# A change to a kernel

A Trainium2 kernel in raw Bass. Each change is traced through the code before it is run; then its result is given, and at the end why.

## The inputs

From the reference program:

~~~python
kernel_name = 'mk_flamingo_gated_d1_seqx_r4_ab7b42'
~~~

The reference program's inputs, by name, type and shape:

~~~text
x: float32 [4, 512, 1024]
ctx_4096: float32 [4, 64, 1024]
mask_BxSxS2_ff0: float32 [4, 512, 64]
g_xattn: float32 [1]
g_ffn: float32 [1]
L0_xattn_wq: float32 [1024, 4096]
L0_xattn_wk: float32 [1024, 1024]
L0_xattn_wv: float32 [1024, 1024]
L0_xattn_wo: float32 [4096, 1024]
L0_ffn_weight: float32 [1024, 1024]
L0_ffn_bias: float32 [1024]
L0_ffn_gate_w: float32 [8, 1024]
L0_ffn_in_channel_scale: float32 [8, 1024]
L0_ffn_out_channel_scale: float32 [8, 1024]
~~~

## The kernel

This version passes the check below. Parts that the changes do not touch are left out, as marked.

~~~python
from contextlib import ExitStack
import concourse.bass as bass
import numpy as np
from concourse import mybir
ALU = mybir.AluOpType
ACT = mybir.ActivationFunctionType
AX = mybir.AxisListType
F32 = mybir.dt.float32
F32R = mybir.dt.float32r
P = 128
B, S, D = 4, 512, 1024
SK = 64
HQ, HKV, DK = 32, 8, 128
E = 8
EPS = 1e-5
T = B * S
KT = D // P
HP = HQ // 2
HALF = DK // 2
TT = S // P
CTX = B * SK
GP = HKV // 2
NLN = T // P
PB = 2
NQ = 4
QW = D // NQ
BT = 256
# ... lines 28 to 33 stand in the diff
        return
    eng.wait_ge(semaphore, count)
def three(pe, out, hi, lo, rhs_hi, rhs_lo, first, last, **kw):
    pe.matmul(out, hi, rhs_hi, start=first, stop=False, **kw)
    pe.matmul(out, hi, rhs_lo, start=False, stop=False, **kw)
    return pe.matmul(out, lo, rhs_hi, start=False, stop=last, **kw)
def prepare(nc, a, scratch, x_hi, x_lo, w_raw, w_hi, w_lo, ident):
# ... lines 41 to 44 left out
    with ExitStack() as ctx:
        def sb(name, shape, dt=F32):
            return ctx.enter_context(nc.sbuf_tensor(name, shape, dt))
        def sem(name):
            return ctx.enter_context(nc.semaphore(name))
# ... lines 50 to 100 left out
        def half(h):
            return slice(h * KH, (h + 1) * KH)
        @block.sync
        def _(sp):
# ... lines 105 to 113 left out
            for h in range(2):
                src = a["ctx_t"].rearrange("(k p) t -> p k t", p=P)[:, half(h)]
                sp.dma_start(ctx_raw[:, half(h)], src).then_inc(ctx_in[h], 16)
# ... lines 117 to 155 left out
        def _(act):
            def split_unit(n):
                act.wait_ge(w_in[n % 4], 16 * (n // 4 + 1))
                for h in range(2):
                    wait(act, kv_done, 2 * (n - 2) + h + 1)
                    nc.scalar.copy(w_hi[:, n % 2, half(h)], raw(n)[:, half(h)]).then_inc(w_hi_ready, 1)
# ... lines 162 to 166 left out
            def value_high(g):
                act.wait_ge(kv_done, 2 * (g + HKV) + 2)
                wait(act, v_stored[g % 2], 32 * (g // 2))
                nc.scalar.copy(v_hi[:, g % 2], kv_ps[g % 4][:, 0:CTX]).then_inc(v_hi_ready, 1)
# ... lines 171 to 175 left out
            def store_keys(gp):
                act.wait_ge(k_roped, gp + 1)
                for c in range(2):
                    act.dma_start(scratch["keys"][c, gp * P:(gp + 1) * P, :], k_rot[:, 2 * c, :]).then_inc(k_stored, 16)
            def store_values(g):
                act.wait_ge(v_lo_ready, g + 1)
                for c, part in enumerate((v_hi, v_lo)):
                    act.dma_start(scratch["values"][c, g], part[:, g % 2].bitcast(F32)).then_inc(v_stored[g % 2], 16)
            act.dma_start(ident[:], a["ident"]).then_inc(ident_in, 16)
            act.dma_start(cos_k[:], a["cos_k"]).then_inc(tables_in, 16)
            act.dma_start(sin_k[:], a["sin_k"]).then_inc(tables_in, 16)
            for h in range(2):
                act.wait_ge(ctx_in[h], 16)
                nc.scalar.copy(ctx_hi[:, half(h)], ctx_raw[:, half(h)]).then_inc(ctx_hi_ready, 1)
# ... lines 190 to 205 left out
        def _(pool):
            def reciprocal_deviation(i):
# ... lines 208 to 212 left out
                nc.gpsimd.tensor_tensor(mean_rstd[at], mean_var[:, i % 2, 0:1], rstd[at], ALU.mult).then_inc(mean_rstd_ready, 1)
                pool.wait_ge(mean_rstd_ready, i + 1)
                nc.gpsimd.tensor_tensor(shift[at], mean_rstd[at], minus_one[:], ALU.mult).then_inc(shift_ready, 1)
# ... lines 216 to 219 left out
            for n in range(UNITS):
                for h in range(2):
                    pool.wait_ge(w_hi_ready, 2 * n + h + 1)
                    nc.gpsimd.tensor_tensor(w_lo[:, n % 2, half(h)], raw(n)[:, half(h)], w_hi[:, n % 2, half(h)].bitcast(F32),
                                            ALU.subtract).then_inc(w_lo_ready, 1)
# ... lines 225 to 227 left out
        def _(dve):
            def statistics(i):
# ... lines 230 to 237 left out
                nc.vector.tensor_scalar(var_eps[:, i % 2:i % 2 + 1], mean_var[:, i % 2, 1:2], EPS, None,
                                        ALU.add).then_inc(var_ready, 1)
            def rotate(gp):
# ... lines 241 to 243 left out
                nc.vector.tensor_tensor(k_rot[:, 0], k1, cos_k[:], ALU.mult)
                nc.vector.tensor_tensor(k_rot[:, 1], k2, sin_k[:], ALU.mult)
                nc.vector.tensor_tensor(k_rot[:, 2], k2, cos_k[:], ALU.mult)
                nc.vector.tensor_tensor(k_rot[:, 3], k1, sin_k[:], ALU.mult).then_inc(k_read, 1)
                dve.wait_ge(k_read, gp + 1)
                nc.vector.tensor_tensor(k_rot[:, 0], k_rot[:, 0], k_rot[:, 1], ALU.subtract)
                nc.vector.tensor_tensor(k_rot[:, 2], k_rot[:, 2], k_rot[:, 3], ALU.add).then_inc(k_roped, 1)
            def value_low(g):
                dve.wait_ge(v_hi_ready, g + 1)
                wait(dve, v_stored[g % 2], 32 * (g // 2))
                nc.vector.tensor_tensor(v_lo[:, g % 2], kv_ps[g % 4][:, 0:CTX], v_hi[:, g % 2].bitcast(F32),
                                        ALU.subtract).then_inc(v_lo_ready, 1)
            def turned_low(i):
                dve.wait_ge(x_hi_ready, i + 1)
                for j in range(2):
                    at = (slice(None), slice(4 * j, 4 * j + 4), slice(i * P, (i + 1) * P))
                    last = nc.vector.tensor_tensor(x_lo[at], xt_ps[2 * (i % 2) + j][:], x_hi[at].bitcast(F32), ALU.subtract)
                last.then_inc(x_lo_ready, 1)
            statistics(0)
            for h in range(2):
                dve.wait_ge(ctx_hi_ready, h + 1)
                nc.vector.tensor_tensor(ctx_lo[:, half(h)], ctx_raw[:, half(h)], ctx_hi[:, half(h)].bitcast(F32),
                                        ALU.subtract).then_inc(ctx_lo_ready, 1)
# ... lines 267 to 272 left out
                if HKV <= n - 1 < NU:
                    value_low(n - 1 - HKV)
                if n >= 2:
                    turned_low(n - 2)
def load_wo(sp, a, wo_raw, wo_in, q, hp):
    return sp.dma_start(wo_raw[:, hp % WO_BUFS], a["wo"][bass.ds(q, 1), hp].rearrange("o p h n -> p (o h) n")
                        ).then_inc(wo_in[hp % WO_BUFS], 16)
def load_probs(sp, scratch, p_hi, p_lo, p_in, pair, hp):
    for n, part in enumerate((p_hi, p_lo)):
        src = scratch["probs"][n, hp, :, pair * PB * S:(pair + 1) * PB * S]
        sp.dma_start(part[:, hp].bitcast(F32), src).then_inc(p_in[hp], 16)
def attend(nc, a, scratch, x_hi, x_lo, w_raw, w_hi, w_lo, ident, following):
    STEPS_G = 2 * B
    STEPS = HKV * STEPS_G
    with ExitStack() as ctx:
        def sb(name, shape, dt=F32):
            return ctx.enter_context(nc.sbuf_tensor(name, shape, dt))
        def ps(name, shape):
# ... lines 291 to 318 stand in the diff
        w_lo_ready = sem("w_lo_ready")
        key_zeroed = sem("key_zeroed")
        key_in = sem("key_in")
        key_hi_ready = sem("key_hi_ready")
        key_lo_ready = sem("key_lo_ready")
        q_done = sem("q_done")
        prod_ready = sem("prod_ready")
        rot_ready = sem("rot_ready")
# ... lines 327 to 346 stand in the diff
            end = HKV - 1 if peel_last else HKV
            with eng.Fori(1, end) as g:
                for j in range(STEPS_G):
                    slot(g, j, False)
            if peel_last:
                for j in range(STEPS_G):
# ... lines 353 to 355 left out
        def has(g, j, lag):
            if isinstance(g, int):
                return 0 <= g * STEPS_G + j - lag < STEPS
            return True
        @block.sync
        def _(sp):
            def load_w(hp, c):
# ... lines 363 to 373 stand in the diff
                    load_keys(g + 1)
                if last and j == STEPS_G - 1:
                    sp.wait_ge(w_lo_ready, 2 * (HP - 1))
                    for hp in range(WO_BUFS):
                        load_wo(sp, a, following["wo_raw"], following["wo_in"], 0, hp)
                if last and j == STEPS_G:
# ... lines 380 to 386 stand in the diff
                    load_w(hp, 0)
                    load_w(hp, 1)
                if has(g, j, 3):
                    i = (j - 3) % 2
                    hp, b = 2 * g + (j - 3) // B, (j - 3) % B
# ... lines 392 to 403 stand in the diff
        def _(pe):
            def queries(g, j, c, ks):
                b = j % B
                u = STEPS_G * g + j
                hp = 2 * g + j // B
                if b == 0 and ks[0] == 0:
                    wait(pe, w_hi_ready, 2 * (hp - 1) + c + 1)
                    wait(pe, w_lo_ready, 2 * (hp - 1) + c + 1)
                if c == 0 and ks[0] == 0:
                    wait(pe, prod_ready, 2 * u - 2)
                for k in ks:
                    at = (slice(None), k, slice(b * S, (b + 1) * S))
# ... lines 416 to 418 left out
                    last.then_inc(q_done, 1)
            def slot(g, j, last_g):
                u = STEPS_G * g + j
                if has(g, j, 0):
                    queries(g, j, 0, range(KT))
                    queries(g, j, 1, range(KT // 2))
# ... lines 425 to 433 stand in the diff
                        last = three(pe, st_ps[:], key_hi[:, c, b, :], key_lo[:, c, b, :], q_hi[:, c, :], q_lo[:, c, :],
                                     c == 0, c == 1)
# ... lines 436 to 454 stand in the diff
            def split_w(hp, c):
                act.wait_ge(w_in[c], 16 * hp)
                wait(act, q_done, 2 * B * hp - 1 + c)
                nc.scalar.copy(w_hi[:, c], w_raw[:, c]).then_inc(w_hi_ready, 1)
# ... lines 459 to 490 stand in the diff
            def split_w(hp, c):
                pool.wait_ge(w_hi_ready, 2 * (hp - 1) + c + 1)
                nc.gpsimd.tensor_tensor(w_lo[:, c], w_raw[:, c], w_hi[:, c].bitcast(F32), ALU.subtract).then_inc(w_lo_ready, 1)
            def slot(g, j, last):
                u = STEPS_G * g + j
                hp = 2 * g + j // B
# ... lines 497 to 555 stand in the diff
    with ExitStack() as ctx:
        def sb(name, shape, dt=F32):
            return ctx.enter_context(nc.sbuf_tensor(name, shape, dt))
        def ps(name, shape):
            return ctx.enter_context(nc.psum_tensor(name, shape, F32))
        def sem(name):
            return ctx.enter_context(nc.semaphore(name))
        NBUF = WO_BUFS
        VW_AHEAD, WO_AHEAD = 2, 5
        NACC = QW // P * PB
        PAIRS = B // PB
# ... lines 567 to 569 left out
        vw_hi = sb("vw_hi", [P, NBUF, PB, QW], F32R)
        vw_lo = sb("vw_lo", [P, NBUF, PB, QW], F32R)
        attn_sb = ahead["y"][:].rearrange("p (d b) t -> p d b t", b=PB)
        gate = sb("gate_x", [P, 1])
        tanh_gate = sb("tanh_gate_x", [P, 1])
        vw_ps = [ps(f"vw_ps{i}", [P, 2, QW]) for i in range(NBUF)]
        acc_ps = [ps(f"acc_ps{i}", [P, S]) for i in range(NACC)]
        gate_in = sem("gate_x_in")
        gate_ready = sem("gate_x_ready")
        vt_in = [sem(f"vt_in{g}") for g in range(HKV)]
        p_in, wo_in, pt_stored = early["p_in"], early["wo_in"], early["pt_stored"]
# ... lines 581 to 597 left out
        def place(pair, q, hp):
            return (pair * NQ + q) * HP + hp
        @block.sync
        def _(sp):
            def load_values(g):
                for n, part in enumerate((vt_hi, vt_lo)):
                    sp.dma_start(part[:, g].bitcast(F32), scratch["values"][n, g]).then_inc(vt_in[g], 16)
            def replace_probs(hp):
                sp.wait_ge(av_done, place(0, NQ - 1, hp) + 1)
                load_probs(sp, scratch, p_hi, p_lo, p_in, 1, hp)
            def quarter(pair, q, after=()):
                for hp in range(HP):
                    wait(sp, wo_lo_ready, place(pair, q, hp) - NBUF + 1)
                    load_wo(sp, a, wo_raw, wo_in, q, hp)
                    if hp in after:
                        replace_probs(after[hp])
            load_values(0)
            sp.dma_start(gate[:], a["g_xattn"]).then_inc(gate_in, 16)
            for hp in range(HP):
                if hp % 2 == 0 and hp // 2 + 1 < HKV:
# ... lines 618 to 624 stand in the diff
                    sp.wait_ge(wo_lo_ready, hp - NBUF + 1)
                    load_wo(sp, a, wo_raw, wo_in, 0, hp)
            LAG = 8
            with sp.Fori(1, NQ - 1) as q:
                quarter(0, q)
            quarter(0, NQ - 1, after={hp + LAG: hp for hp in range(HP - LAG)})
            quarter(1, 0, after={hp - HP + LAG: hp for hp in range(HP - LAG, HP)})
# ... lines 632 to 634 left out
            sp.dma_start(ahead["attn"][:], attn_block(scratch, 0)).then_inc(ahead["attn_in"], 16)
            for name in ("g_ffn", "row_is_hi", "gate_t"):
                sp.dma_start(ahead[name][:], a[name]).then_inc(ahead["small_in"], 16)
            sp.wait_ge(wo_lo_ready, PAIRS * NQ * HP)
            sp.dma_start(ahead["x"], x_block(a, 0)).then_inc(ahead["x_in"], 16)
        @block.tensor
        def _(pe):
            def values_wo(pair, q, hp):
                n, i, g = place(pair, q, hp), hp % NBUF, hp // 2
                if isinstance(n, int) and n < HP and n % 2 == 0:
# ... lines 645 to 648 left out
                cols = slice(pair * PB * SK, (pair + 1) * PB * SK)
                for h in range(2):
                    last = three(pe, vw_ps[i][:, h, :], vt_hi[:, g, cols], vt_lo[:, g, cols],
                                 wo_hi[:, i, h, :], wo_lo[:, i, h, :], True, True)
                last.then_inc(vw_done, 1)
            def probs_times(pair, q, hp):
                n, i = place(pair, q, hp), hp % NBUF
                pe.wait_ge(vw_hi_ready, n + 1)
                pe.wait_ge(vw_lo_ready, n + 1)
                pe.wait_ge(p_in[hp], 32 * (pair + 1))
                for bank in range(NACC):
                    d, b = bank // PB, bank % PB
                    if hp == 0:
                        wait(pe, acc_read, NACC * (pair * NQ + q - 1) + bank + 1)
                    last = three(pe, acc_ps[bank][:], vw_hi[:, i, b, d * P:(d + 1) * P], vw_lo[:, i, b, d * P:(d + 1) * P],
                                 p_hi[:, hp, b * S:(b + 1) * S], p_lo[:, hp, b * S:(b + 1) * S], hp == 0, hp == HP - 1)
                    if hp == HP - 1 and bank < NACC - 1:
                        last.then_inc(acc_done, 1)
                last.then_inc(av_done, 1)
            def quarter(pair, q, following):
                for hp in range(HP):
                    if hp + VW_AHEAD < HP:
                        values_wo(pair, q, hp + VW_AHEAD)
                    elif following is not None:
                        values_wo(*following, hp + VW_AHEAD - HP)
                    probs_times(pair, q, hp)
# ... lines 675 to 678 left out
        def _(act):
            def split_wo(pair, q, hp):
                n, i = place(pair, q, hp), hp % NBUF
                act.wait_ge(wo_in[i], 16 * ((pair * NQ + q) * (HP // NBUF) + hp // NBUF + 1))
                wait(act, vw_done, n - NBUF + 1)
                nc.scalar.copy(wo_hi[:, i], wo_raw[:, i]).then_inc(wo_hi_ready, 1)
            def split_vw(pair, q, hp):
                n, i = place(pair, q, hp), hp % NBUF
                act.wait_ge(vw_done, n + 1)
                wait(act, av_done, n - NBUF + 1)
                for b in range(PB):
                    for h in range(2):
                        done = nc.scalar.copy(vw_hi[h * SK:(h + 1) * SK, i, b, :], vw_ps[i][b * SK:(b + 1) * SK, h, :])
                done.then_inc(vw_hi_ready, 1)
            def quarter(pair, q, following):
                for hp in range(HP):
                    for ahead, split in ((VW_AHEAD, split_vw), (WO_AHEAD, split_wo)):
                        if hp + ahead < HP:
                            split(pair, q, hp + ahead)
                        elif following is not None:
                            split(*following, hp + ahead - HP)
                wait(act, attn_stored, 16 * (pair * NQ + q))
                for bank in range(NACC):
                    if bank < NACC - 1:
                        act.wait_ge(acc_done, (NACC - 1) * (pair * NQ + q) + bank + 1)
                    else:
                        act.wait_ge(av_done, HP * (pair * NQ + q + 1))
                    nc.scalar.activation(attn_sb[:, bank // PB, bank % PB, :], acc_ps[bank][:], ACT.Copy,
                                         scale=tanh_gate[:, 0:1]).then_inc(acc_read, 1)
                act.wait_ge(acc_read, NACC * (pair * NQ + q + 1))
                dst = scratch["attn"].rearrange("(q d p) t -> q p d t", p=P, d=QW // P)[bass.ds(q, 1), :, :, pair * PB * S:(pair + 1) * PB * S]
                act.dma_start(dst.rearrange("o p d t -> p (o d) t"), attn_sb.rearrange("p d b t -> p d (b t)")).then_inc(attn_stored, 16)
# ... lines 711 to 721 left out
        def _(pool):
            for pair in range(PAIRS):
                with pool.Fori(0, NQ) as q:
                    for hp in range(HP):
                        i = hp % NBUF
                        pool.wait_ge(wo_hi_ready, place(pair, q, hp) + 1)
                        nc.gpsimd.tensor_tensor(wo_lo[:, i], wo_raw[:, i], wo_hi[:, i].bitcast(F32),
                                                ALU.subtract).then_inc(wo_lo_ready, 1)
        @block.vector
        def _(dve):
            for pair in range(PAIRS):
                with dve.Fori(0, NQ) as q:
                    for hp in range(HP):
                        i = hp % NBUF
                        dve.wait_ge(vw_hi_ready, place(pair, q, hp) + 1)
                        for b in range(PB):
                            for h in range(2):
                                at = (slice(h * SK, (h + 1) * SK), i, b)
                                done = nc.vector.tensor_tensor(vw_lo[at], vw_ps[i][b * SK:(b + 1) * SK, h, :],
                                                               vw_hi[at].bitcast(F32), ALU.subtract)
                        done.then_inc(vw_lo_ready, 1)
# ... lines 743 to 746 left out
def feed(nc, a, scratch, ident, out, attn_stored, ahead):
    NT = BT // P
    NC = NT * 2
    HW = D // 2
# ... lines 751 to 753 left out
    with ExitStack() as ctx:
        def sb(name, shape, dt=F32):
            return ctx.enter_context(nc.sbuf_tensor(name, shape, dt))
        def ps(name, shape):
            return ctx.enter_context(nc.psum_tensor(name, shape, F32))
        def sem(name):
            return ctx.enter_context(nc.semaphore(name))
# ... lines 761 to 846 left out
        def has(i, lag):
            return 0 <= i - lag < NB if isinstance(i, int) else True
        @block.sync
        def _(sp):
            def load(i):
                wait(sp, ta_done, i)
                sp.dma_start(attn_in_sb[:], attn_block(scratch, i)).then_inc(attn_in, 16)
                wait(sp, x1_ready, i)
                sp.dma_start(x_in_sb, x_block(a, i)).then_inc(x_in, 16)
            def slot(i, j):
                if has(i, -2):
                    load(i + 2)
                if has(i, 1):
                    for c in range(NC):
                        sp.wait_ge(y_ready, NC * (i - 1) + c + 1)
                        dst = out.rearrange("(i n p) (h w) -> i n h p w", p=P, n=NT, h=2)[bass.ds(i - 1, 1), c // 2, c % 2]
                        sp.dma_start(dst.rearrange("o p w -> (o p) w"), y[:, c]).then_inc(y_stored[c], 16)
# ... lines 864 to 870 left out
            sp.wait_ge(attn_stored, 16 * B // PB * NQ)
# ... lines 872 to 974 left out
        def _(act):
            def copy_out_scales(i, c):
                act.wait_ge(os_done, NC * i + c + 1)
                wait(act, y_part_ready, NC * i + c - 1)
                nc.scalar.copy(out_scale[:, c % 2], o_ps[:]).then_inc(os_copied, 1)
            def normalise(i, j):
                act.wait_ge(shift_ready, i + 1)
                wait(act, tb_done, i)
                for t in range(NT):
                    done = nc.scalar.activation(x1n[:, t], x1[:, j, t], ACT.Identity, bias=shift[:, t:t + 1], scale=rstd[:, t:t + 1])
                done.then_inc(x1n_ready, 1)
            def high(i, j, m):
                act.wait_ge(xs_ready, NW * i + m + 1)
                nc.scalar.copy(xs_hi[:, j, 2 * m:2 * m + 2, :], xs[:, 2 * m:2 * m + 2, :]).then_inc(xs_hi_ready, 1)
# ... lines 989 to 992 left out
            def slot(i, j):
                if has(i, 0):
                    act.wait_ge(tb_done, i + 1)
                    for m in range(NW):
                        done = nc.scalar.copy(x1n_t[:, 2 * m:2 * m + 2, :], wk[m][:].rearrange("p (k t) -> p k t", k=2))
                    done.then_inc(x1n_t_ready, 1)
# ... lines 999 to 1003 left out
                if has(i, 0):
                    act.wait_ge(logits_done, i + 1)
                    wait(act, lt_done, i)
                    nc.scalar.copy(logits_t[:], r_ps[0:E, 0:BT]).then_inc(logits_copied, 1)
                    act.wait_ge(r_shift_ready, i + 1)
                    nc.scalar.activation(r_exp[:], routing[:], ACT.Exp).then_inc(r_exp_ready, 1)
                if has(i, 1):
                    copy_out_scales(i - 1, 1)
                if has(i, 0):
                    act.wait_ge(rt_done, i + 1)
                    wait(act, os_done, NC * (i - 1))
                    nc.scalar.copy(r_stack_t[0:R, j, :], r_ps[0:R, 0:BT]).then_inc(r_stack_t_ready, 1)
# ... lines 1016 to 1041 left out
        def _(pool):
            def add(i, j, c):
# ... lines 1044 to 1047 left out
                nc.gpsimd.tensor_tensor(y[:, c], y_part[:, c % 2], x1b[:, j, t, h * HW:(h + 1) * HW], ALU.add).then_inc(y_ready, 1)
            def slot(i, j):
                if has(i, 0):
                    wait(pool, y_ready, NC * (i - 1))
                    pool.wait_ge(x1_ready, i + 1)
                    nc.gpsimd.tensor_tensor(x1b[:, j], x1[:, j], bias[:].unsqueeze(1).to_broadcast([P, NT, D]), ALU.add).then_inc(x1b_ready, 1)
                if has(i, 1):
                    add(i - 1, 1 - j, 0)
                if has(i, -1):
# ... lines 1057 to 1060 left out
                    nc.gpsimd.tensor_tensor(shift[:], mean_var[:, :, 0], rstd[:], ALU.mult).then_inc(mean_scaled, 1)
                    pool.wait_ge(mean_scaled, i + 2)
                    nc.gpsimd.tensor_tensor(shift[:], shift[:], minus_one[:], ALU.mult).then_inc(shift_ready, 1)
# ... lines 1064 to 1072 left out
            pool.wait_ge(attn_stored, 16 * B // PB * NQ)
# ... lines 1074 to 1080 left out
        def _(dve):
            def scaled(i, c):
# ... lines 1083 to 1085 left out
                nc.vector.tensor_tensor(y_part[:, c % 2], f_ps[c % 2][:], out_scale[:, c % 2], ALU.mult).then_inc(y_part_ready, 1)
            def residual(i, j):
# ... lines 1088 to 1091 left out
                for t in range(NT):
                    for h in range(2):
                        at = (slice(None), t, slice(h * HW, (h + 1) * HW))
                        done = nc.vector.tensor_tensor(x1[:, j][at], wk[2 * t + h][:], x_in_sb[at], ALU.add)
                done.then_inc(x1_ready, 1)
                dve.wait_ge(x1_ready, i + 1)
                for t in range(NT):
                    for h in range(2):
                        done = nc.vector.bn_stats(stats[:, t, h, :], x1[:, j, t, h * HW:(h + 1) * HW])
                done.then_inc(stats_ready, 1)
            def slot(i, j):
# ... lines 1103 to 1108 left out
                if has(i, -1):
                    for t in range(NT):
                        done = nc.vector.bn_aggr(mean_var[:, t, :], stats[:, t])
                    done.then_inc(mean_ready, 1)
                    dve.wait_ge(mean_ready, i + 2)
                    nc.vector.tensor_scalar(var_eps[:], mean_var[:, :, 1], EPS, None, ALU.add).then_inc(var_ready, 1)
                if has(i, 0):
                    logits = r_ps[:, BT:BT + NT * E].rearrange("p (t e) -> p t e", e=E)
                    dve.wait_ge(lt_done, i + 1)
                    nc.vector.tensor_reduce(r_max[:], logits, AX.X, ALU.max).then_inc(r_max_ready, 1)
                    dve.wait_ge(r_max_ready, i + 1)
                    nc.vector.tensor_tensor(routing[:], logits, r_max[:].unsqueeze(2).to_broadcast([P, NT, E]),
                                            ALU.subtract).then_inc(r_shift_ready, 1)
                    dve.wait_ge(r_exp_ready, i + 1)
                    nc.vector.tensor_reduce(r_sum[:], r_exp[:], AX.X, ALU.add).then_inc(r_sum_ready, 1)
# ... lines 1124 to 1126 left out
                    nc.vector.tensor_tensor(routing[:], r_exp[:], r_inv[:].unsqueeze(2).to_broadcast([P, NT, E]),
                                            ALU.mult).then_inc(routing_ready, 1)
                    dve.wait_ge(routing_ready, i + 1)
                    wait(dve, rt_done, i)
                    nc.vector.tensor_copy(r_stack[:, :, 0:2, :], routing[:].unsqueeze(2).to_broadcast([P, NT, 2, E])).then_inc(r_hi_ready, 1)
                    dve.wait_ge(r_hi_ready, i + 1)
                    for n in range(2):
                        done = nc.vector.tensor_tensor(r_stack[:, :, 2 + n, :], routing[:], r_stack[:, :, 0, :].bitcast(F32), ALU.subtract)
                    done.then_inc(r_stack_ready, 1)
                if has(i, 1):
                    scaled(i - 1, 1)
                if has(i, 0):
                    def low(m):
                        dve.wait_ge(xs_hi_ready, NW * i + m + 1)
                        at = (slice(None), slice(2 * m, 2 * m + 2))
                        nc.vector.tensor_tensor(xs_lo[:, j][at], xs[at], xs_hi[:, j][at].bitcast(F32), ALU.subtract).then_inc(xs_lo_ready, 1)
                    dve.wait_ge(is_done, i + 1)
                    wait(dve, xs_lo_ready, NW * i)
                    for m in range(NW):
                        at = (slice(None), slice(2 * m, 2 * m + 2))
                        nc.vector.tensor_tensor(xs[at], wk[m][:].rearrange("p (k t) -> p k t", k=2), x1n_t[at], ALU.mult).then_inc(xs_ready, 1)
# ... lines 1148 to 1153 left out
            def zero():
                nc.vector.memset(zeros[:], 0.0).then_inc(zeroed, 1)
                dve.wait_ge(zeroed, 1)
                for n in range(2):
                    nc.vector.tensor_copy(scale_stack[:, n], zeros[:, 0:1].to_broadcast([P, D]))
                    done = nc.vector.tensor_copy(r_stack_t[:, n], zeros[:, 0:1].to_broadcast([P, BT]))
                done.then_inc(zeroed, 1)
            def stack_scales():
# ... lines 1162 to 1164 left out
                nc.vector.tensor_scalar(scale_raw[:, 1], scale_raw[:, 1], tanh_gate[0:R, 0:1], None, ALU.mult).then_inc(scales_step, 1)
# ... lines 1166 to 1168 left out
                nc.vector.tensor_tensor(scale_lo[:], scale_raw[:], scale_hi[:].bitcast(F32), ALU.subtract).then_inc(scales_step, 1)
                dve.wait_ge(scales_step, 3)
                nc.vector.tensor_scalar(scale_lo[:], scale_lo[:], row_is_hi[:, 1:2], None, ALU.mult).then_inc(scales_step, 1)
                dve.wait_ge(scales_step, 4)
                dve.wait_ge(zeroed, 2)
                nc.vector.scalar_tensor_tensor(out=scale_stack[0:R], in0=scale_hi[:].bitcast(F32), scalar=row_is_hi[:, 0:1], in1=scale_lo[:],
                                               op0=ALU.mult, op1=ALU.add).then_inc(stack_ready, 1)
                dve.wait_ge(bias_in, 16)
                nc.vector.tensor_scalar(bias[:], bias[:], tanh_gate[:, 0:1], None, ALU.mult).then_inc(bias_ready, 1)
# ... lines 1178 to 1188 left out
def build(nc, a, out):
    scratch = {
        "keys": nc.dram_tensor("keys_scratch", (2, HKV * HALF, CTX), F32, kind="Internal").ap(),
        "values": nc.dram_tensor("values_scratch", (2, HKV, P, CTX), F32, kind="Internal").ap(),
        "probs": nc.dram_tensor("probs_scratch", (2, HP, P, T), F32, kind="Internal").ap(),
        "attn": nc.dram_tensor("attn_scratch", (D, T), F32, kind="Internal").ap(),
    }
    with ExitStack() as kept:
        ident = kept.enter_context(nc.sbuf_tensor("ident", [P, P], F32))
        w_raw = kept.enter_context(nc.sbuf_tensor("w_raw", [P, 2, KT, P], F32))
        with ExitStack() as until_feed:
            x_hi, x_lo = (until_feed.enter_context(nc.sbuf_tensor(name, [P, KT, T], F32R, side="right")) for name in ("x_hi", "x_lo"))
            w_hi, w_lo = (until_feed.enter_context(nc.sbuf_tensor(name, [P, 2, KT, P], F32R, side="right")) for name in ("w_hi", "w_lo"))
            prepare(nc, a, scratch, x_hi, x_lo, w_raw, w_hi, w_lo, ident)
            def as_wo(w):
                return w[:].rearrange("p c k n -> p (c k n)").rearrange("p (i h n) -> p i h n", i=WO_BUFS, h=2)
            def as_probs(x):
                return x[:].rearrange("p k (h t) -> p (k h) t", t=PB * S)
            early = {"p_hi": as_probs(x_hi), "p_lo": as_probs(x_lo), "wo_raw": as_wo(w_raw)}
            for name, count in (("p_in", HP), ("wo_in", WO_BUFS), ("pt_stored", 2)):
                early[name] = [kept.enter_context(nc.semaphore(f"{name}{i}")) for i in range(count)]
            attend(nc, a, scratch, x_hi, x_lo, w_raw, w_hi, w_lo, ident, early)
# ... lines 1211 to 1216 left out
            project(nc, a, scratch, early, as_wo(w_hi), as_wo(w_lo), attn_stored, ahead)
        feed(nc, a, scratch, ident, out, attn_stored, ahead)
def constants():
    inv_freq = (np.float32(1.0) / np.float32(10000.0) ** (np.arange(0, DK, 2, dtype=np.float32) / np.float32(DK)))
    angle = np.arange(S, dtype=np.float32)[:, None] * inv_freq.astype(np.float32)[None, :]
    cos = np.concatenate([np.cos(angle).T] * 2, 0).astype(np.float32)
    sin = np.concatenate([np.sin(angle).T] * 2, 0).astype(np.float32)
    scale = np.float32(1.0) / np.sqrt(np.float32(DK))
    row = np.arange(4 * E)
    is_hi = np.stack([row // E % 2 == 0, row // E % 2 == 1], 1).astype(np.float32)
    return {
        "row_is_hi": is_hi,
        "ident": np.eye(P, dtype=np.float32), "cos_q": cos, "sin_q": sin,
        "cos_k": np.tile(cos[:, :SK] * scale, (1, B)), "sin_k": np.tile(sin[:, :SK] * scale, (1, B)),
    }
def laid_out(x, ctx_4096, mask_BxSxS2_ff0, g_xattn, g_ffn, L0_xattn_wq, L0_xattn_wk, L0_xattn_wv, L0_xattn_wo,
             L0_ffn_weight, L0_ffn_bias, L0_ffn_gate_w, L0_ffn_in_channel_scale, L0_ffn_out_channel_scale):
    n = np.asarray
    wk = n(L0_xattn_wk).reshape(KT, P, GP, 2, 2, HALF).transpose(2, 4, 1, 0, 3, 5).reshape(HKV, P, KT, P)
    wv = n(L0_xattn_wv).reshape(KT, P, HKV, P).transpose(2, 1, 0, 3)
# ... lines 1237 to 1243 stand in the diff
        "wo": n(L0_xattn_wo).reshape(HP, 2, P, NQ, QW).transpose(3, 0, 2, 1, 4),
        "weight_t": n(L0_ffn_weight).T,
        "bias": np.broadcast_to(n(L0_ffn_bias), (P, D)),
        "gate_t": n(L0_ffn_gate_w).T.reshape(KT, P, E).transpose(1, 0, 2),
        "scales": np.stack([np.tile(n(s), (4, 1)) for s in (L0_ffn_in_channel_scale, L0_ffn_out_channel_scale)], 1),
    }
def kernel(**inputs):
# ... lines 1251 to 1254 left out
    for name, value in (laid_out(**inputs) | constants()).items():
        value = np.ascontiguousarray(value)
# ... lines 1257 to 1261 left out
    return r.results[0]["out_y"].reshape(_OUT[0])
~~~

## The check

Each version is built for the chip and then run in the instruction-level simulator with its race detector on. The run must end, and the outputs must be finite and agree with the reference within bounds. A version can fail by a data race, a semaphore race, a deadlock, NaN or inf, wrong values, a read of memory that it has not written, or a refusal by the build. The simulator fills memory that was never written with NaN and refuses most reads of bytes that still belong to an earlier tile.

## Change 1, to the kernel above

~~~diff
--- before.py
+++ after.py
@@ -28,6 +28,8 @@
 NB = T // BT
 WO_BUFS = 4
 EARLY_P = 4
+BLK = 32
+NBLK = S // BLK
 R = 4 * E
 def wait(eng, semaphore, count):
     if isinstance(count, int) and count <= 0:
@@ -291,28 +293,32 @@
             return ctx.enter_context(nc.psum_tensor(name, shape, F32))
         def sem(name):
             return ctx.enter_context(nc.semaphore(name))
-        key_raw = sb("key_raw", [P, 2, B, P])
+        key_raw = sb("key_raw", [P, 2, B, SK])
         key_hi = sb("key_hi", [P, 2, B, P], F32R)
         key_lo = sb("key_lo", [P, 2, B, P], F32R)
         cos_q = sb("cos_q", [P, S])
         sin_q = sb("sin_q", [P, S])
-        mask = sb("mask", [P, B, TT, SK])
-        rot = sb("rot", [P, 4, S])
+        mask = sb("mask", [P, B, S])
+        prod = sb("prod", [P, 2, S])
+        rot = sb("rot", [P, 2, S])
         q_hi = sb("q_hi", [P, 2, S], F32R)
         q_lo = sb("q_lo", [P, 2, S], F32R)
-        scores_t = sb("scores_t", [P, S])
-        shifted = sb("shifted", [P, TT, 2, SK])
-        exps = sb("exps", [P, TT, 2, SK])
-        probs = sb("probs", [P, TT, 2, SK])
-        row_max = sb("row_max", [P, TT, 2])
-        row_sum = sb("row_sum", [P, TT, 2])
-        row_inv = sb("row_inv", [P, TT, 2])
+        masked = sb("masked", [P, S])
+        shifted = sb("shifted", [P, NBLK, BLK])
+        probs = sb("probs", [P, NBLK, BLK])
+        part_max = sb("part_max", [P, NBLK])
+        part_sum = sb("part_sum", [P, NBLK])
+        row_max = sb("row_max", [P, NBLK])
+        row_sum = sb("row_sum", [P, NBLK])
+        row_inv = sb("row_inv", [P, NBLK])
+        pt = sb("pt", [P, S])
         pt_hi = sb("pt_hi", [P, 2, S], F32R)
         pt_lo = sb("pt_lo", [P, 2, S], F32R)
         q_ps = [ps(f"q_ps{i}", [P, S]) for i in range(4)]
         st_ps = ps("st_ps", [P, S])
-        s_ps = ps("s_ps", [P, TT, 2, SK])
-        pt_ps = ps("pt_ps", [P, S])
+        s_ps = ps("s_ps", [P, NBLK, BLK])
+        rope_ps = ps("rope_ps", [P, S])
+        part_ps = ps("part_ps", [P, 2, NBLK])
         consts_in = sem("att_consts_in")
         w_in = [sem(f"w_in{c}") for c in range(2)]
         w_hi_ready = sem("w_hi_ready")
@@ -327,20 +333,27 @@
         q_hi_ready = sem("q_hi_ready")
         q_lo_ready = sem("q_lo_ready")
         st_done = sem("st_done")
-        st_copied = sem("st_copied")
-        s_done = sem("s_done")
         masked_ready = sem("masked_ready")
+        s_ready = sem("s_ready")
+        part_max_ready = sem("part_max_ready")
+        max_moved = sem("max_moved")
         max_ready = sem("max_ready")
         shifted_ready = sem("shifted_ready")
         exps_ready = sem("exps_ready")
+        part_sum_ready = sem("part_sum_ready")
+        sum_moved = sem("sum_moved")
         sum_ready = sem("sum_ready")
         inv_ready = sem("inv_ready")
         probs_ready = sem("probs_ready")
-        pt_done = sem("pt_done")
+        pt_ready = sem("pt_ready")
         pt_hi_ready = sem("pt_hi_ready")
         pt_lo_ready = sem("pt_lo_ready")
         pt_stored = following["pt_stored"]
         block = ctx.enter_context(nc.Block())
+        def own_block(part, h):
+            return part[h * HALF:(h + 1) * HALF].rearrange("f c b (k n l) -> f (c b) k n l", k=2, n=2)[:, :, :, h]
+        def raw_keys(h):
+            return key_raw[h * HALF:(h + 1) * HALF].rearrange("f c b (k l) -> f (c b) k l", k=2)
         def over_key_heads(eng, slot, peel_last):
             for j in range(STEPS_G):
                 slot(0, j, False)
@@ -363,11 +376,11 @@
                 wait(sp, w_lo_ready, 2 * (hp - 2) + c + 1)
                 sp.dma_start(w_raw[:, c], a["wq"][bass.ds(hp, 1), c].rearrange("o p k n -> p (o k) n")).then_inc(w_in[c], 16)
             def load_keys(g):
-                wait(sp, key_lo_ready, g)
+                wait(sp, key_lo_ready, 2 * g)
                 for c in range(2):
                     for h in range(2):
                         src = scratch["keys"][c].rearrange("(g f) t -> g f t", f=HALF)[bass.ds(g, 1)]
-                        sp.dma_start(key_raw[h * HALF:(h + 1) * HALF, c, :, h * SK:(h + 1) * SK],
+                        sp.dma_start(key_raw[h * HALF:(h + 1) * HALF, c],
                                      src.rearrange("o f (b s) -> (o f) b s", b=B)).then_inc(key_in, 16)
             def slot(g, j, last):
                 if j == 2 and not last:
@@ -380,7 +393,7 @@
                     sp.wait_ge(q_done, 2 * STEPS)
                     for hp in range(EARLY_P):
                         for parity in range(2):
-                            sp.wait_ge(pt_stored[parity], 32 * (2 * hp + 1))
+                            sp.wait_ge(pt_stored[parity], 64 * (2 * hp + 1))
                         load_probs(sp, scratch, following["p_hi"], following["p_lo"], following["p_in"], 0, hp)
                 if j % B == 1 and not (last and j >= B):
                     hp = 2 * g + j // B + 1
@@ -392,12 +405,12 @@
                     wait(sp, pt_hi_ready, STEPS_G * g + j - 2)
                     wait(sp, pt_lo_ready, STEPS_G * g + j - 2)
                     for n, part in enumerate((pt_hi, pt_lo)):
-                        dst = scratch["probs"][n][bass.ds(hp, 1), :, b * S:(b + 1) * S].rearrange("o p t -> (o p) t")
-                        sp.dma_start(dst, part[:, i].bitcast(F32)).then_inc(pt_stored[i], 16)
+                        dst = scratch["probs"][n][bass.ds(hp, 1), :, b * S:(b + 1) * S].rearrange("o (h k l) t -> k (o h) l t", h=2, k=2)
+                        for k in range(2):
+                            sp.dma_start(dst[k], part[k * SK:(k + 1) * SK, i].bitcast(F32)).then_inc(pt_stored[i], 16)
             sp.dma_start(cos_q[:], a["cos_q"]).then_inc(consts_in, 16)
             sp.dma_start(sin_q[:], a["sin_q"]).then_inc(consts_in, 16)
             sp.dma_start(mask[:], a["mask"]).then_inc(consts_in, 16)
-            sp.wait_ge(key_zeroed, 1)
             load_keys(0)
             over_key_heads(sp, slot, True)
         @block.tensor
@@ -425,9 +438,9 @@
                 if has(g, j, 1):
                     b = (j - 1) % B
                     if j == 1:
-                        pe.wait_ge(key_hi_ready, g + 1)
-                        pe.wait_ge(key_lo_ready, g + 1)
-                    wait(pe, st_copied, u - 1)
+                        pe.wait_ge(key_hi_ready, 2 * (g + 1))
+                        pe.wait_ge(key_lo_ready, 2 * (g + 1))
+                    wait(pe, masked_ready, u - 1)
                     for c in range(2):
                         pe.wait_ge(q_hi_ready, 2 * u - 1 + c)
                         pe.wait_ge(q_lo_ready, 2 * u - 1 + c)
@@ -436,19 +449,6 @@
                     last.then_inc(st_done, 1)
                 if has(g, j, 0):
                     queries(g, j, 1, range(KT // 2, KT))
-                if has(g, j, 2):
-                    pe.wait_ge(probs_ready, u - 1)
-                    wait(pe, pt_hi_ready, u - 2)
-                    wait(pe, pt_lo_ready, u - 2)
-                    for i in range(TT):
-                        last = pe.transpose(pt_ps[:, i * P:(i + 1) * P], probs[:, i].rearrange("p h s -> p (h s)"), ident[:])
-                    last.then_inc(pt_done, 1)
-                if has(g, j, 1):
-                    pe.wait_ge(st_copied, u)
-                    wait(pe, masked_ready, u - 1)
-                    for i in range(TT):
-                        last = pe.transpose(s_ps[:, i].rearrange("p h s -> p (h s)"), scores_t[:, i * P:(i + 1) * P], ident[:])
-                    last.then_inc(s_done, 1)
             over_key_heads(pe, slot, False)
         @block.scalar
         def _(act):
@@ -459,32 +459,30 @@
             def slot(g, j, last):
                 u = STEPS_G * g + j
                 hp = 2 * g + j // B
-                if has(g, j, 3):
-                    i = (j - 3) % 2
-                    act.wait_ge(pt_done, u - 2)
-                    wait(act, pt_stored[i], 32 * (4 * g + (j - 3) // 2))
-                    nc.scalar.copy(pt_hi[:, i], pt_ps[:]).then_inc(pt_hi_ready, 1)
                 if j % B == 0 and has(g, j, 0) and not (isinstance(g, int) and g == 0 and j == 0):
                     split_w(hp, 1)
                 if j == 1:
                     act.wait_ge(key_in, 64 * (g + 1))
+                    if isinstance(g, int) and g == 0:
+                        act.wait_ge(key_zeroed, 1)
                     wait(act, st_done, u - 1)
-                    nc.scalar.copy(key_hi[:], key_raw[:]).then_inc(key_hi_ready, 1)
+                    for h in range(2):
+                        nc.scalar.copy(own_block(key_hi, h), raw_keys(h)).then_inc(key_hi_ready, 1)
                 if has(g, j, 1):
                     for c in range(2):
                         act.wait_ge(rot_ready, 2 * u - 1 + c)
                         wait(act, st_done, u - 1)
-                        nc.scalar.copy(q_hi[:, c], rot[:, 2 * c]).then_inc(q_hi_ready, 1)
+                        nc.scalar.copy(q_hi[:, c], rot[:, c]).then_inc(q_hi_ready, 1)
                 if has(g, j, 2):
                     act.wait_ge(shifted_ready, u - 1)
-                    wait(act, probs_ready, u - 2)
-                    nc.scalar.activation(exps[:], shifted[:], ACT.Exp).then_inc(exps_ready, 1)
+                    nc.scalar.activation(shifted[:], shifted[:], ACT.Exp).then_inc(exps_ready, 1)
+                if has(g, j, 3):
+                    i = (j - 3) % 2
+                    act.wait_ge(pt_ready, u - 2)
+                    wait(act, pt_stored[i], 64 * (4 * g + (j - 3) // 2))
+                    nc.scalar.copy(pt_hi[:, i], pt[:]).then_inc(pt_hi_ready, 1)
                 if j % B == B - 1 and not (last and j >= B):
                     split_w(hp + 1, 0)
-                if has(g, j, 1):
-                    act.wait_ge(st_done, u)
-                    wait(act, s_done, u - 1)
-                    nc.scalar.copy(scores_t[:], st_ps[:]).then_inc(st_copied, 1)
             over_key_heads(act, slot, True)
         @block.gpsimd
         def _(pool):
@@ -497,59 +495,87 @@
                 if j % B == 0 and has(g, j, 0) and not (isinstance(g, int) and g == 0 and j == 0):
                     split_w(hp, 1)
                 if j == 1:
-                    pool.wait_ge(key_hi_ready, g + 1)
-                    nc.gpsimd.tensor_tensor(key_lo[:], key_raw[:], key_hi[:].bitcast(F32), ALU.subtract).then_inc(key_lo_ready, 1)
+                    for h in range(2):
+                        pool.wait_ge(key_hi_ready, 2 * g + h + 1)
+                        nc.gpsimd.tensor_tensor(own_block(key_lo, h), raw_keys(h), own_block(key_hi, h).bitcast(F32),
+                                                ALU.subtract).then_inc(key_lo_ready, 1)
+                        pool.wait_ge(key_lo_ready, 2 * g + h + 1)
                 if has(g, j, 1):
                     for c in range(2):
                         pool.wait_ge(q_hi_ready, 2 * u - 1 + c)
-                        nc.gpsimd.tensor_tensor(q_lo[:, c], rot[:, 2 * c], q_hi[:, c].bitcast(F32),
+                        nc.gpsimd.tensor_tensor(q_lo[:, c], rot[:, c], q_hi[:, c].bitcast(F32),
                                                 ALU.subtract).then_inc(q_lo_ready, 1)
+                if has(g, j, 3):
+                    i = (j - 3) % 2
+                    pool.wait_ge(pt_hi_ready, u - 2)
+                    wait(pool, pt_stored[i], 64 * (4 * g + (j - 3) // 2))
+                    nc.gpsimd.tensor_tensor(pt_lo[:, i], pt[:], pt_hi[:, i].bitcast(F32), ALU.subtract).then_inc(pt_lo_ready, 1)
                 if has(g, j, 2):
                     pool.wait_ge(inv_ready, u - 1)
-                    wait(pool, pt_done, u - 2)
-                    nc.gpsimd.tensor_tensor(probs[:], exps[:], row_inv[:].unsqueeze(3).to_broadcast([P, TT, 2, SK]),
+                    wait(pool, pt_ready, u - 2)
+                    nc.gpsimd.tensor_tensor(probs[:], shifted[:], row_inv[:].unsqueeze(2).to_broadcast([P, NBLK, BLK]),
                                             ALU.mult).then_inc(probs_ready, 1)
                 if j % B == B - 1 and not (last and j >= B):
                     split_w(hp + 1, 0)
             over_key_heads(pool, slot, True)
         @block.vector
         def _(dve):
+            def both_halves(out, part, moved, op):
+                for half in range(2):
+                    here, there = (slice(n * SK, (n + 1) * SK) for n in (half, 1 - half))
+                    done = nc.vector.tensor_tensor(out[here], part[here], moved[there], op)
+                return done
             def slot(g, j, last):
                 u = STEPS_G * g + j
                 if has(g, j, 1):
                     q1, q2 = q_ps[2 * ((j - 1) % 2)][:], q_ps[2 * ((j - 1) % 2) + 1][:]
                     dve.wait_ge(q_done, 2 * u)
+                    nc.vector.tensor_tensor(rope_ps[:], q1, cos_q[:], ALU.mult)
+                    nc.vector.tensor_tensor(prod[:, 0], q2, sin_q[:], ALU.mult).then_inc(prod_ready, 1)
+                    nc.vector.tensor_tensor(prod[:, 1], q1, sin_q[:], ALU.mult)
+                    dve.wait_ge(prod_ready, 2 * u - 1)
+                    wait(dve, q_lo_ready, 2 * u - 3)
+                    nc.vector.tensor_tensor(rot[:, 0], rope_ps[:], prod[:, 0], ALU.subtract).then_inc(rot_ready, 1)
+                    dve.wait_ge(rot_ready, 2 * u - 1)
+                    nc.vector.tensor_tensor(rope_ps[:], q2, cos_q[:], ALU.mult).then_inc(prod_ready, 1)
+                    dve.wait_ge(prod_ready, 2 * u)
                     wait(dve, q_lo_ready, 2 * u - 2)
-                    nc.vector.tensor_tensor(rot[:, 0], q1, cos_q[:], ALU.mult)
-                    nc.vector.tensor_tensor(rot[:, 1], q2, sin_q[:], ALU.mult).then_inc(prod_ready, 1)
-                    nc.vector.tensor_tensor(rot[:, 2], q2, cos_q[:], ALU.mult)
-                    dve.wait_ge(prod_ready, 2 * u - 1)
-                    nc.vector.tensor_tensor(rot[:, 0], rot[:, 0], rot[:, 1], ALU.subtract).then_inc(rot_ready, 1)
-                    nc.vector.tensor_tensor(rot[:, 3], q1, sin_q[:], ALU.mult).then_inc(prod_ready, 1)
-                    dve.wait_ge(prod_ready, 2 * u)
-                    nc.vector.tensor_tensor(rot[:, 2], rot[:, 2], rot[:, 3], ALU.add).then_inc(rot_ready, 1)
+                    nc.vector.tensor_tensor(rot[:, 1], rope_ps[:], prod[:, 1], ALU.add).then_inc(rot_ready, 1)
                 if has(g, j, 2):
                     b = (j - 2) % B
-                    dve.wait_ge(s_done, u - 1)
-                    wait(dve, exps_ready, u - 2)
-                    nc.vector.tensor_tensor(shifted[:], s_ps[:], mask[:, b].unsqueeze(2).to_broadcast([P, TT, 2, SK]),
-                                            ALU.add).then_inc(masked_ready, 1)
+                    dve.wait_ge(st_done, u - 1)
+                    nc.vector.tensor_tensor(masked[:], st_ps[:], mask[:, b], ALU.add).then_inc(masked_ready, 1)
                     dve.wait_ge(masked_ready, u - 1)
-                    nc.vector.tensor_reduce(row_max[:], shifted[:], AX.X, ALU.max).then_inc(max_ready, 1)
+                    nc.vector.transpose(s_ps[:].rearrange("p n k -> p (n k)"), masked[:]).then_inc(s_ready, 1)
+                    dve.wait_ge(s_ready, u - 1)
+                    nc.vector.tensor_reduce(part_max[:], s_ps[:], AX.X, ALU.max).then_inc(part_max_ready, 1)
+                    dve.wait_ge(part_max_ready, u - 1)
+                    nc.vector.tensor_copy(part_ps[:, 0], part_max[:]).then_inc(max_moved, 1)
+                    dve.wait_ge(max_moved, u - 1)
+                    both_halves(row_max, part_max, part_ps[:, 0], ALU.max).then_inc(max_ready, 1)
                     dve.wait_ge(max_ready, u - 1)
-                    nc.vector.tensor_tensor(shifted[:], shifted[:], row_max[:].unsqueeze(3).to_broadcast([P, TT, 2, SK]),
+                    wait(dve, probs_ready, u - 2)
+                    nc.vector.tensor_tensor(shifted[:], s_ps[:], row_max[:].unsqueeze(2).to_broadcast([P, NBLK, BLK]),
                                             ALU.subtract).then_inc(shifted_ready, 1)
                 if has(g, j, 3):
                     i = (j - 3) % 2
-                    dve.wait_ge(pt_hi_ready, u - 2)
-                    nc.vector.tensor_tensor(pt_lo[:, i], pt_ps[:], pt_hi[:, i].bitcast(F32), ALU.subtract).then_inc(pt_lo_ready, 1)
+                    dve.wait_ge(probs_ready, u - 2)
+                    wait(dve, pt_hi_ready, u - 4)
+                    wait(dve, pt_lo_ready, u - 4)
+                    nc.vector.transpose(pt[:], probs[:].rearrange("p n k -> p (n k)")).then_inc(pt_ready, 1)
                 if has(g, j, 2):
                     dve.wait_ge(exps_ready, u - 1)
+                    nc.vector.tensor_reduce(part_sum[:], shifted[:], AX.X, ALU.add).then_inc(part_sum_ready, 1)
+                    dve.wait_ge(part_sum_ready, u - 1)
+                    nc.vector.tensor_copy(part_ps[:, 1], part_sum[:]).then_inc(sum_moved, 1)
+                    dve.wait_ge(sum_moved, u - 1)
+                    both_halves(row_sum, part_sum, part_ps[:, 1], ALU.add).then_inc(sum_ready, 1)
+                    dve.wait_ge(sum_ready, u - 1)
                     wait(dve, probs_ready, u - 2)
-                    nc.vector.tensor_reduce(row_sum[:], exps[:], AX.X, ALU.add).then_inc(sum_ready, 1)
-                    dve.wait_ge(sum_ready, u - 1)
                     nc.vector.reciprocal(row_inv[:], row_sum[:]).then_inc(inv_ready, 1)
-            nc.vector.memset(key_raw[:], 0.0).then_inc(key_zeroed, 1)
+            for part in (key_hi, key_lo):
+                done = nc.vector.memset(part[:].bitcast(F32), 0.0)
+            done.then_inc(key_zeroed, 1)
             dve.wait_ge(consts_in, 48)
             over_key_heads(dve, slot, False)
 def project(nc, a, scratch, early, wo_hi, wo_lo, attn_stored, ahead):
@@ -618,7 +644,7 @@
                     load_values(hp // 2 + 1)
                 if hp == HP - 2:
                     for i in range(2):
-                        sp.wait_ge(pt_stored[i], 32 * HP * B // 2)
+                        sp.wait_ge(pt_stored[i], 64 * HP * B // 2)
                 if hp >= EARLY_P:
                     load_probs(sp, scratch, p_hi, p_lo, p_in, 0, hp)
                 if hp >= NBUF:
@@ -1237,7 +1263,7 @@
     return {
         "x": n(x).reshape(T, D),
         "ctx_t": n(ctx_4096).reshape(CTX, D).T,
-        "mask": n(mask_BxSxS2_ff0).reshape(B, TT, P, SK).transpose(2, 0, 1, 3),
+        "mask": np.repeat(n(mask_BxSxS2_ff0).transpose(2, 0, 1).reshape(2, 1, BLK, B, S), 2, 1).reshape(P, B, S),
         "g_xattn": np.broadcast_to(n(g_xattn), (P, 1)), "g_ffn": np.broadcast_to(n(g_ffn), (P, 1)),
         "wq": n(L0_xattn_wq).reshape(KT, P, HP, 2, 2, HALF).transpose(2, 4, 1, 0, 3, 5).reshape(HP, 2, P, KT, P),
         "wkv": np.concatenate([wk, wv], 0),
~~~

### Trace

1. Hunks in order.
- Constants `BLK = 32`, `NBLK = 16`.
- Buffers: `key_raw` halves; `mask` becomes [P,B,S]; `rot` splits into `prod` and `rot`; `exps` and `scores_t` go; `masked`, `pt`, `part_max`, `part_sum`, `rope_ps`, `part_ps` come; `pt_ps` goes.
- Semaphores renamed or added; helpers `own_block`, `raw_keys`.
- SP: key loads, probability stores in two partition halves, `pt_stored` counts 64 per step.
- PE: both transpose blocks go.
- ACT: two key copies, exp in place, `pt_hi` from `pt`.
- Pool: two key subtractions, `pt_lo` moves here.
- DVE: RoPE through `rope_ps`, block transposes, cross-half reductions, two memsets.
- `project` waits for 64 per step; host mask layout.

2. SBUF, in bytes per partition. Kept: ident 512, w_raw 8192, x_hi/x_lo 131072, w_hi/w_lo 16384, together 156160. Attend: key_raw 2048, key_hi/lo 8192, cos/sin 4096, mask 8192, prod/rot 8192, q_hi/lo 8192, masked/shifted/probs 6144, five small ones 320, pt 2048, pt_hi/lo 8192, together 55616. Total 211776. The Trainium skill's SBUF page leaves about 208 KiB, so a little over 1,000 remain. PSUM: q_ps four banks, then st, s, rope and part: eight.

3. Key layout. `own_block` takes columns k*64 + h*32 + l of 128, holding key k*32 + l of head h. Its free dims are 8, 2, 32. Partitions h*64.. hold that head's features, so the other head's columns must be zero. Who zeroes them? `nc.vector.memset(part[:].bitcast(F32), 0.0)` on `key_hi` and `key_lo`, with `key_zeroed` on the second; DVE is FIFO. ACT waits for `key_zeroed` before its first copy, Pool follows `key_hi_ready`, PE waits for both at 2*(g+1). Later g values rewrite only the own columns. `feed` zeroes its F32R stacks by a copy from `zeros`; here a memset writes under an F32 view. DMA already fills F32R buffers under such a view, but no printed line shows a compute write doing so. Some build risk remains.

4. Key reuse. `load_keys(g + 1)` waits for `key_lo_ready` 2(g+1), two increments per head; the subtractions follow the ACT reads. ACT rewrites `key_hi` at u = 8g+1 after `st_done` 8g, all earlier score products. `key_in` still grows by 64 per head.

5. Block transpose. Score partition 32q+l, query 32n+i becomes `s_ps[32q+i, n, l]`. Quadrants 0,1,2,3 hold (k,h) = (0,0),(0,1),(1,0),(1,1). A reduction over the last axis covers 32 keys; the partner half is 64 partitions away. `both_halves` joins 0:64 with 64:128 and the reverse, so maxima and sums cover all 64 keys of the same head. The VectorE page describes independent 32x32 blocks. The output is 4-byte, which the PSUM page lets VectorE write.

6. Operands. Does `both_halves` read two SBUF inputs from different quadrants? No: `part` is SBUF and `moved` is `part_ps`. RoPE reads q_ps with SBUF, then rope_ps with SBUF; the mask add reads st_ps with SBUF; the max subtraction reads s_ps with SBUF. None has two PSUM tensor inputs. Pool operands are all SBUF.

7. Mask: host transpose (SK,B,S), reshape (2,1,32,B,S), repeat on axis 1 gives (k,h,l), the score partition order.

8. RoPE counts. At u=1 the first `prod_ready` is 1, `rot[:, 0]` gives `rot_ready` 1, the second product gives 2, then `rot_ready` 2. At u=5 the waits are 9 and 10. The `prod[:, 1]` write precedes the second increment on in-order DVE. `rope_ps` is rewritten after `rot_ready` 2u-1. `rot[:, 0]` waits for `q_lo_ready` 2u-3, the previous c=0; `rot[:, 1]` for 2u-2, the previous c=1. PE's wait at 2u-2 covers all q_ps reads of slot u-1.

9. Scores. PE slot u writes `st_ps` after `masked_ready` u-1, the mask add of step u-2 in DVE slot u. That add needs `st_done` u-1 from PE slot u-1. No cycle; the removed transposes left no waits on `st_copied`, `s_done` or `pt_done`.

10. Softmax chain. Each dependent DVE pair has a wait: masked, s, part_max, max_moved, max, and likewise for sums. `shifted` is overwritten after `probs_ready` u-2, the Pool read of step u-3. Exp in place ends before `exps_ready`, which both the sum and, through `inv_ready`, Pool follow. `row_inv` also waits for `probs_ready` u-2.

11. Is `pt` overwritten early? DVE slot u needs the readers of step u-4 done, which is `pt_hi_ready` and `pt_lo_ready` at u-3, but the code says `u - 4`. At u=4 both are skipped. However, it also waits for `probs_ready` u-2 = 2, which Pool slot 3 raises on `probs`, issued after that slot's `pt_lo`. The TensorE page gives GPSIMD as strict FIFO per Q7, and the GPSIMD page says completion needs all eight cores; each core keeps the same partitions, so `probs` completing means `pt_lo` completed. `pt_lo` itself waited for `pt_hi_ready` 1, so ACT had read. At u=10 the same path gives `probs_ready` 8 and `pt_lo` count 7. In the drain, u=66 waits for 64, raised in Pool slot 65 after its `pt_lo`. Closed by Pool's order of the two blocks.

12. Deadlock test at slot u. DVE shifts after Pool slot u-1 raises `probs_ready`; ACT exps; DVE transposes into `pt`; ACT copies `pt_hi`; Pool makes `pt_lo`; DVE meanwhile makes `row_inv`; Pool multiplies after `pt_ready` u-2 and `inv_ready` u-1. Every edge points forward.

13. Stores. Four DMAs per step add 64. Step s waits for 64*(s//2): for j=3, g=0 none; j=5 needs 64; j=2, g=1 (s=7) needs 64*3 on parity 1. The early load needs 64*(2*hp+1); the end needs 64*32, matching 32 steps per parity. `dst[k]` has shape [2,32,512] and source [64,512], with element order h*32+l on both sides, landing at row h*64+k*32+l as the value rows expect. Must shapes match?

14. Weighing. No race, cycle, stale read or wrong index was found. The riskiest access is the `pt` overwrite with its short `u - 4` waits, closed by `dve.wait_ge(probs_ready, u - 2)` and Pool's order. What remains is refusal by the build over the unequal DMA shapes or the F32R memset view. A pass is forecast.

Verdict before the run: it passes the check (chance of passing: 73 in 100).

### Result

The version failed with a data race.

~~~text
RaceCondition: Single-core race (core 0)
WRITE(gate_x) without proper synchronization with prior op READ(pt_hi) that updates pt_stored1 to 2000, but this WRITE only waited on pt_stored1 >= 1984. Both are SDMA packets (numbered per (queue, engine) ring, over the whole run, in the order their producers registered them): prior is packets on HWDGE queue of SP (qSPDynamicHW) engines 0,1 (#365 on engine 0); current is packets on HWDGE queue of SP (qSPDynamicHW) engines 0,1,2,3,4,5,6,7,8,9,10,11,12,13,14,15 (#371 on engine 0): the two DMAs spray these bytes over their engines differently (or the simulator does not know which engine moves wh [cut]
Prior Instruction I-1830 :  SP DMACopy wait:S[pt_lo_ready]>=64 out=[dt.float32@probs_scratch_set+3933696:[[131072, 2], [2048, 32], [1, 512]]] in=[dt.float32@pt_hi_set+512:[[1024, 64], [1, 1], [1, 512]]] queue=qSPDynamicHW mode=Copy oob_is_err=True cce_op=AluOpType.bypass single_packet=False ant_dge_precooked=False  update:S[pt_stored1]+=16
Current Instruction I-4442 :  SP DMACopy out=[dt.float32@gate_x_set:[[1, 128], [1, 1]]] in=[dt.float32@in_g_xattn_set:[[1, 128], [1, 1]]] queue=qSPDynamicHW mode=Copy oob_is_err=True cce_op=AluOpType.bypass single_packet=False ant_dge_precooked=True  update:S[gate_x_in]+=16
~~~

## Trying a fix

The message sets the load of `gate_x` against a store's read of `pt_hi`, whose SBUF bytes it reuses. Count 1984 is 64*31 on `pt_stored1`, known through ACT's copy for step 63; 2000 adds that step's first store. SP issues the gate load without waiting for it. The change's `dst[k]` has slowest dimension 2 against 64 source partitions, so that store runs on engines 0 and 1, while the gate load spans 0 to 15; a ring orders a later write only behind its own reads. The former [128, 512] store likely shared the gate load's spread. The message is cut after that remark. Both parities must finish first: 16 steps of four 16-counts per 32 steps give 64*HP*B//2 = 2048 each. The existing wait at `hp == HP - 2` is too late; before `load_values(0)` it covers every project load and the writers behind `vt_in`.

~~~diff
--- before.py
+++ after.py
@@ -638,4 +638,6 @@
                     if hp in after:
                         replace_probs(after[hp])
+            for i in range(2):
+                sp.wait_ge(pt_stored[i], 64 * HP * B // 2)
             load_values(0)
             sp.dma_start(gate[:], a["g_xattn"]).then_inc(gate_in, 16)
@@ -643,7 +645,4 @@
                 if hp % 2 == 0 and hp // 2 + 1 < HKV:
                     load_values(hp // 2 + 1)
-                if hp == HP - 2:
-                    for i in range(2):
-                        sp.wait_ge(pt_stored[i], 64 * HP * B // 2)
                 if hp >= EARLY_P:
                     load_probs(sp, scratch, p_hi, p_lo, p_in, 0, hp)
~~~

All stores are issued before SP enters `project`, so waiting for 2048 on both parities cannot deadlock, and afterwards no DMA still reads `pt_hi` or `pt_lo`. The moved wait also precedes every probability load it covered before. No tile or count changes. The remaining risk is a second fault that the first one hid, in the left-out lines or in the values of the new softmax; a pass is likely. Chance of passing: 84 in 100.

The patched version stopped with an error in the simulator.

~~~text
RuntimeError: Attempt to update semaphore #133 y_stored2 but uncleared and last updated by x_lo_ready
~~~

### A second try, on top of the first

The `gate_x` race is gone: the run now reaches `feed`, so the first cause held and a hidden fault shows. Semaphore #133 now serves `y_stored2`, but was last updated as `x_lo_ready` of `prepare` and never cleared. The NeuronCore has 256 semaphores, of which some are reserved; the message suggests that the phases likely draw unused numbers until none is left. The change removes `st_copied`, `s_done` and `pt_done`, and adds `s_ready`, `part_max_ready`, `max_moved`, `part_sum_ready`, `sum_moved` and `pt_ready`: three more, likely pushing the last ones of `feed` onto used numbers. The repair gives back three. Five of the new ones are raised and awaited by DVE alone, each wait following its raise. `s_ready` can therefore count three per step, 3u-5 to 3u-3, and `part_sum_ready` two, 2u-3 and 2u-2.

~~~diff
--- before.py
+++ after.py
@@ -336,11 +336,8 @@
         masked_ready = sem("masked_ready")
         s_ready = sem("s_ready")
-        part_max_ready = sem("part_max_ready")
-        max_moved = sem("max_moved")
         max_ready = sem("max_ready")
         shifted_ready = sem("shifted_ready")
         exps_ready = sem("exps_ready")
         part_sum_ready = sem("part_sum_ready")
-        sum_moved = sem("sum_moved")
         sum_ready = sem("sum_ready")
         inv_ready = sem("inv_ready")
@@ -548,9 +545,9 @@
                     dve.wait_ge(masked_ready, u - 1)
                     nc.vector.transpose(s_ps[:].rearrange("p n k -> p (n k)"), masked[:]).then_inc(s_ready, 1)
-                    dve.wait_ge(s_ready, u - 1)
-                    nc.vector.tensor_reduce(part_max[:], s_ps[:], AX.X, ALU.max).then_inc(part_max_ready, 1)
-                    dve.wait_ge(part_max_ready, u - 1)
-                    nc.vector.tensor_copy(part_ps[:, 0], part_max[:]).then_inc(max_moved, 1)
-                    dve.wait_ge(max_moved, u - 1)
+                    dve.wait_ge(s_ready, 3 * u - 5)
+                    nc.vector.tensor_reduce(part_max[:], s_ps[:], AX.X, ALU.max).then_inc(s_ready, 1)
+                    dve.wait_ge(s_ready, 3 * u - 4)
+                    nc.vector.tensor_copy(part_ps[:, 0], part_max[:]).then_inc(s_ready, 1)
+                    dve.wait_ge(s_ready, 3 * u - 3)
                     both_halves(row_max, part_max, part_ps[:, 0], ALU.max).then_inc(max_ready, 1)
                     dve.wait_ge(max_ready, u - 1)
@@ -567,7 +564,7 @@
                     dve.wait_ge(exps_ready, u - 1)
                     nc.vector.tensor_reduce(part_sum[:], shifted[:], AX.X, ALU.add).then_inc(part_sum_ready, 1)
-                    dve.wait_ge(part_sum_ready, u - 1)
-                    nc.vector.tensor_copy(part_ps[:, 1], part_sum[:]).then_inc(sum_moved, 1)
-                    dve.wait_ge(sum_moved, u - 1)
+                    dve.wait_ge(part_sum_ready, 2 * u - 3)
+                    nc.vector.tensor_copy(part_ps[:, 1], part_sum[:]).then_inc(part_sum_ready, 1)
+                    dve.wait_ge(part_sum_ready, 2 * u - 2)
                     both_halves(row_sum, part_sum, part_ps[:, 1], ALU.add).then_inc(sum_ready, 1)
                     dve.wait_ge(sum_ready, u - 1)
~~~

The semaphore total returns to that of the passing kernel, so `y_stored2` should again get an unused number. At u=2 the waits are 1, 2, 3 and 1, 2; at u=65 they are 190, 191, 192 and 127, 128, matching 64 steps. Each wait still follows its own DVE producer, so no ordering is lost. The remaining risks are how numbers are handed out, which is inferred, and the values, not yet compared. Chance of passing: 88 in 100.

The patched version passed the check.

The run confirms both repairs together; the patched version was not run on a chip. The patch cures the store clash and keeps the split stores. It gives up the overlap of SP's first loads in `project` with the last stores; no run tested whether any of those after the `gate_x` load needs the wait. "16 steps of four 16-counts per 32 steps" is wrong: each parity has 32 steps of four 16-counts, 2048. How semaphore numbers are handed out was guessed; the pass agrees with it but does not prove it.

## Why change 1 failed

What decides the first fault is which engines a DMA uses. The DMA page picks the largest k up to 16 that divides both sides' slowest dimensions, 2 and 64 for the split store. Within one ring a later packet's write comes after an earlier packet's read; nothing orders different engines. Before the change the 128-partition store and the 128-partition `gate_x` load split alike, so ring order was enough for any bytes that the two shared; the lines that would give the address of `gate_x` before the change are left out. On a chip `gate_x` could overwrite values before they are stored (not run).

The second fault is one of resources: a semaphore that another name has already raised may not be raised again until it is cleared. The simulator's error states that; the skill's overview gives 256 per NeuronCore, and some are reserved. The kernel before the change needed three fewer in `attend`, and the version with that total again passed. This bears out the count.

The trace in hindsight. Step 13 came closest. It noted that `dst[k]` has shape [2,32,512] and the source [64,512], but used that only to check the element order and to ask whether the shapes must match. It never computed k, which fell from 16 to 2.

No step checked the reuse of buffers across the phase boundary. Step 13 counted the final total of 64*32 correctly but did not ask what runs before that wait. Step 14's "No race" was therefore unfounded, and its feared refusals, over unequal shapes and over the F32R memset view, did not occur: the kernel was built. The `pt` overwrite in step 11 was not the reported fault, and the patched version passed with it unchanged.

Step 2 totalled SBUF and PSUM but not semaphores, and step 1 only noted them as renamed or added. Three removed against six added would have shown the growth behind the second message.

To carry over. When a change reshapes a DMA, recompute how many engines it uses, and check each later DMA that reuses its buffer, across phase boundaries too, where only the shared ring and not a semaphore orders the two. Count semaphores added and removed as carefully as bytes.
